# A change to a kernel

A Trainium2 kernel in Tile. Each change is traced through the code before it is run; then its result is given, and at the end why.

## The inputs

From the reference program:

~~~python
kernel_name = 'mk_conv_attn_hybrid_d2_conv_nchw256_68f6f3'
~~~

The reference program's inputs, by name, type and shape:

~~~text
x: float32 [2, 256, 64, 64]
L0_conv_W_in: float32 [256, 512]
L0_conv_conv_w: float32 [256, 4]
L0_conv_conv_b: float32 [256]
L0_conv_W_x: float32 [256, 48]
L0_conv_W_dt: float32 [16, 256]
L0_conv_b_dt: float32 [256]
L0_conv_A_log: float32 [256, 16]
L0_conv_D: float32 [256]
L0_conv_W_out: float32 [256, 256]
L1_attn_ln_gamma: float32 [256]
L1_attn_ln_beta: float32 [256]
L1_attn_f_in_proj_w: float32 [1024, 256]
L1_attn_f_conv_w: float32 [512, 1, 4]
L1_attn_f_conv_b: float32 [512]
L1_attn_f_x_proj_w: float32 [48, 512]
L1_attn_f_dt_proj_w: float32 [512, 16]
L1_attn_f_dt_proj_b: float32 [512]
L1_attn_f_A_log: float32 [512, 16]
L1_attn_f_D: float32 [512]
L1_attn_f_out_proj_w: float32 [256, 512]
L1_attn_b_in_proj_w: float32 [1024, 256]
L1_attn_b_conv_w: float32 [512, 1, 4]
L1_attn_b_conv_b: float32 [512]
L1_attn_b_x_proj_w: float32 [48, 512]
L1_attn_b_dt_proj_w: float32 [512, 16]
L1_attn_b_dt_proj_b: float32 [512]
L1_attn_b_A_log: float32 [512, 16]
L1_attn_b_D: float32 [512]
L1_attn_b_out_proj_w: float32 [256, 512]
L1_ffn_Wr: float32 [256, 8]
L1_ffn_br: float32 [8]
L1_ffn_W1: float32 [8, 256, 256]
L1_ffn_b1: float32 [8, 256]
L1_ffn_g1: float32 [8, 256]
L1_ffn_be1: float32 [8, 256]
L1_ffn_m1: float32 [8, 256]
L1_ffn_v1: float32 [8, 256]
L1_ffn_W2: float32 [8, 256, 256]
L1_ffn_b2: float32 [8, 256]
L1_ffn_g2: float32 [8, 256]
L1_ffn_be2: float32 [8, 256]
L1_ffn_m2: float32 [8, 256]
L1_ffn_v2: float32 [8, 256]
L1_ffn_Wo: float32 [8, 256, 256]
L1_ffn_bo: float32 [8, 256]
~~~

## The kernel

This version passes the check below. Parts that the changes do not touch are left out, as marked.

~~~python
from contextlib import ExitStack
import concourse.bass as bass
import concourse.tile as tile
from concourse import mybir
from concourse.masks import make_identity
from concourse._compat import with_exitstack
F32 = mybir.dt.float32
AF = mybir.ActivationFunctionType
ALU = mybir.AluOpType
AX = mybir.AxisListType
P = 128
NB, C, L = 2, 256, 4096
KC = C // P
T = 512
NCH = L // T
NS = 16
DTR = 16
XC = 64
QN = 8
SG = 4
CG = P // SG
POOL_C = (0, 2, 5)
POOL_HALF = (4, 0)
SUMS = {(0, 0): (-1,), (2, 0): (0, 1), (4, 0): (2, 3), (6, 0): (4,), (7, 0): (5, 6)}
POOL_AT = {0: "b3", 1: "c0 b4", 2: "b5", 3: "c2 b6", 4: "b7", 5: "h4 b8", 6: "c5 b9", 7: "b10"}
HUGE = 1e37
TILES = [(r, col, (col - r) % 2) for r, col in ((0, 0), (1, 1), (0, 1), (1, 0))]
SLOTS = {
# ... lines 29 to 34 left out
AHEAD = 3
AHEAD_SLOTS = dict(x=-7, scale=-5, xs=(-1, 0), conv=(2,), dbc=10, dt=(14, 22), z=(-4, 12))
NARROW_W = {"w_in0": "ew0", "w_in1": "ew1", "w_conv": "eh2"}
FIRST = -60
E = 8
PE_ROOM, PE_BEHIND = 3.8, 2.5
ACT_ROOM, ACT_BEHIND = 2.6, 1.2
V_CW, V_CB, V_DB, V_D, V_A = 0, 4, 5, 6, 7
NV = V_A + NS
M_B, M_G, M_BE, M_M, M_V = range(5)
class Scan:
    def __init__(self, params, din, batch, layer, flip):
        self.params, self.din, self.nj = params, din, din // P
        self.batch, self.layer, self.flip = batch, layer, flip
    def cols(self, c):
        c = NCH - 1 - c if self.flip else c
        return slice(c * T, (c + 1) * T)
class Slots:
    QUEUES = ("sp", "pe", "act", "dve0", "dve", "pool", "pe2")
    def __init__(self):
        self.at = {}
        self.products, self.acts, self.banks = {}, {}, []
    def count(self, slot, products=0, acts=0, banks=()):
        self.products[slot] = self.products.get(slot, 0) + products
        self.acts[slot + 1] = self.acts.get(slot + 1, 0) + acts
        self.banks.extend((slot, slot + n, 1) for n in banks)
    def put(self, slot, queue, fn):
        self.at.setdefault((slot, queue), []).append(fn)
    def run(self, slot, queue):
        for fn in self.at.pop((slot, queue), []):
            fn()
    def run_all(self, first, end):
        for slot in range(first, end):
            for queue in self.QUEUES:
                self.run(slot, queue)
@with_exitstack
def hybrid_kernel(ctx: ExitStack, tc: tile.TileContext, a: dict, out: bass.AP):
    nc = tc.nc
    PSUM = bass.MemoryType.PSUM
    DRAM = bass.MemoryType.DRAM
    const = ctx.enter_context(tc.tile_pool(name="const", bufs=1))
    drp = ctx.enter_context(tc.tile_pool(name="drp", bufs=1, space=DRAM))
    ident = const.tile([P, P], F32, name="ident")
    make_identity(nc, ident)
    columns = const.tile([P, 6], F32, name="columns")
# ... lines 80 to 87 left out
    def in_order():
        ins = nc.cur_bb.bb.instructions
        for x in ins[traced[0] :]:
            if x.engine in tail:
                tc.add_manual_dep(
                    x, tail[x.engine],
                    mybir.DependencyInfo(mybir.DependencyClass.NoSync, mybir.DependencyReason.DATA),
                    reason="in_order",
                )
            tail[x.engine] = x.name
        traced[0] = len(ins)
    t_dram = [drp.tile([P, KC, L], F32, name=f"t_dram{b}") for b in range(NB)]
    n2_dram = [drp.tile([P, NCH, KC, T], F32, name=f"n2_dram{b}") for b in range(NB)]
    nf_dram = [drp.tile([P, NCH, KC, T], F32, name=f"nf_dram{b}") for b in range(NB)]
    sc = const.tile([P, 2, E, KC], F32, name="sc")
    of = const.tile([P, 2, E, KC], F32, name="of")
    wr = const.tile([P, KC, E], F32, name="wr")
    br = const.tile([P, E], F32, name="br")
    early, u_dram, featured = {}, {}, set()
    def rsqrt(dst, src, eps, scale=1.0):
        nc.scalar.activation(dst, src, AF.Ln, bias=eps, scale=scale)
        nc.scalar.activation(dst, dst, AF.Exp, scale=-0.5)
    def over_channels(t):
        return t.rearrange("p (o t) -> p o t", o=1).to_broadcast([P, KC, T])
    with ExitStack() as st:
        wp = st.enter_context(tc.tile_pool(name="wp", bufs=1))
        wk = st.enter_context(tc.tile_pool(name="wk", bufs=1))
        bcp = st.enter_context(tc.tile_pool(name="bcp", bufs=4))
        bcd = st.enter_context(tc.tile_pool(name="bcd", bufs=2, space=DRAM))
        bqp = st.enter_context(tc.tile_pool(name="bqp", bufs=6))
        ps_y = st.enter_context(tc.tile_pool(name="ps_y", bufs=1, space=PSUM))
        ps_d = st.enter_context(tc.tile_pool(name="ps_d", bufs=2, space=PSUM))
        psp = st.enter_context(tc.tile_pool(name="psp", bufs=3, space=PSUM))
        lngb = const.tile([P, 2, KC], F32, name="lngb")
        nc.sync.dma_start(lngb, a["ln_gb"])
        one_row = const.tile([P, 1], F32, name="one_row")
        nc.sync.dma_start(one_row, a["one_row"])
        stack = const.tile([P, CG], F32, name="stack")
# ... lines 126 to 128 left out
        half = const.tile([P, P // 2], F32, name="half")
        nc.vector.tensor_reduce(half, ident.rearrange("p (s c) -> p c s", s=2), AX.X, ALU.add)
        nc.vector.tensor_scalar(half, half, 0.5, None, ALU.mult)
        dbc_rows = const.tile([P, T], F32, name="dbc_rows")
        sl = Slots()
        def load_weights(job, tag, s0):
# ... lines 135 to 137 left out
            def weight(key, home, shape, name):
                if job.layer:
                    w[key] = wp.tile(shape, F32, tag=home, name=f"{name}_{tag}")
                elif key == "dt":
                    w[key] = w["x_dt"][:, nj * XC : nj * XC + shape[1]]
                elif key == "x":
                    w["x_dt"] = wk.tile([P, KC * C], F32, tag="ew2", name=f"{name}_{tag}")
                    w[key] = w["x_dt"][:, : nj * XC].rearrange("p (j n) -> p j n", j=nj)
                else:
                    w[key] = wk.tile(shape, F32, tag=NARROW_W[home], name=f"{name}_{tag}")
            def load_small():
                w["vec"] = wp.tile([P, nj, NV], F32, tag="vec", name=f"vec_{tag}", bufs=2)
                nc.sync.dma_start(w["vec"], job.params["vec"])
            def load_conv():
                weight("conv", "w_conv", [P, nj, 5, P // 2], "w_conv")
                nc.sync.dma_start(w["conv"][:, :, 4, :], job.params["bias"])
            def load_x():
                weight("x", "w_x", [P, nj, XC], "w_x")
                nc.sync.dma_start(w["x"], job.params["W_x"].rearrange("(j p) n -> p j n", p=P))
            def load_dt():
                weight("dt", "w_dt", [XC, job.din], "w_dt")
                for rows in range(0, P if job.layer == 0 else XC, XC):
                    nc.sync.dma_start(w["dt"][rows : rows + XC, :], job.params["W_dt"])
            def load_in(half):
                weight(("in", half), f"w_in{half}", [P, KC, job.din], f"w_in{half}")
                src = job.params["W_in"].rearrange("(k p) n -> p k n", p=P)
                nc.sync.dma_start(w["in", half], src[:, :, half * job.din : (half + 1) * job.din])
            def load_out():
                w["out"] = wp.tile([P, nj, C], F32, tag="w_out", name=f"w_out_{tag}")
                nc.sync.dma_start(w["out"], job.params["W_out"].rearrange("(j p) n -> p j n", p=P))
            def small():
                w["a"] = wp.tile([P, nj, NS], F32, tag="w_a", name=f"w_a_{tag}", bufs=2)
                nc.scalar.activation(w["a"], w["vec"][:, :, V_A:], AF.Exp)
                nc.scalar.mul(w["a"], w["a"], -1.0)
            def halve():
                nc.scalar.mul(w["conv"][:, :, 4, :], w["conv"][:, :, 4, :], 0.5)
            def taps(j):
                for k in range(4):
                    nc.scalar.mul(
                        w["conv"][:, j, k, :], half, w["vec"][:, j, V_CW + k : V_CW + k + 1]
                    )
            def diagonal(j):
                if j == 0:
                    job.diagonal = wp.tile([P, nj, P], F32, tag="w_d", name=f"w_d_{tag}")
                nc.scalar.mul(
                    job.diagonal[:, j, :].rearrange("p (q c) -> p q c", q=SG),
                    ident.rearrange("p (c q) -> p q c", q=SG), w["vec"][:, j, V_D : V_D + 1],
                )
            for j in range(nj):
                sl.put(s0 + 8 * j - 2, "act", lambda j=j: diagonal(j))
            sl.put(s0 - 39, "sp", load_small)
            sl.put(s0 - 31, "act", small)
            sl.put(s0 + 19, "sp", load_out)
            if job is jobs[AHEAD]:
                return
            sl.put(s0 - 34, "sp", load_conv)
            sl.put(s0 - 30, "sp", load_x)
            sl.put(s0 - 26, "sp", load_dt)
            sl.put(s0 - 36, "sp", lambda: load_in(0))
            sl.put(s0 - 24, "sp", lambda: load_in(1))
            sl.put(s0 - 31, "act", halve)
            for j in range(nj):
                sl.put(s0 - 31 + j, "act", lambda j=j: taps(j))
        def start_job(job, tag):
            job.h = wp.tile([P, job.nj, SG, SG], F32, tag="h_state", name=f"h_state_{tag}", bufs=2)
            if job is not jobs[AHEAD]:
                keep(job, "kept", tag)
        def keep(job, home, tag):
            job.kept = wp.tile([P, job.nj, 3], F32, tag=home, name=f"kept_{tag}")
            nc.vector.memset(job.kept, 0.0)
        def stats_of(b):
            st6 = wp.tile([P, KC, NCH, nc.vector.BN_STATS_DIM], F32, tag="st6", name=f"st6_{b}")
            return st6
        def group_norm(st6, jobs_of, tag):
            mv = wk.tile([P, KC, 2], F32, tag="mv", name=f"mv_{tag}")
            for k in range(KC):
                nc.vector.bn_aggr(mv[:, k, :], st6[:, k, :, :].rearrange("p c s -> p (c s)"))
            mean, var = mv[:, :, 0], mv[:, :, 1]
            g16 = wk.tile([P, T], F32, tag="th", name=f"g16_{tag}", bufs=3)
            g16, blk8 = g16[:, : P // 8], g16[:, P : 2 * P]
            nc.vector.tensor_reduce(g16, ident.rearrange("p (g k) -> p g k", k=8), AX.X, ALU.add)
            nc.vector.tensor_scalar(
                blk8.rearrange("p (g k) -> p g k", k=8),
                g16.rearrange("p (g o) -> p g o", o=1).to_broadcast([P, P // 8, 8]),
                1.0 / 8, None, ALU.mult,
            )
            ps = psp.tile([P, T], F32, tag="ps", name=f"gm_{tag}")
            nc.tensor.matmul(ps[:, :KC], blk8, mean, start=True, stop=True)
            dm = wk.tile([P, KC], F32, tag="dm", name=f"dm_{tag}")
            nc.vector.tensor_tensor(dm, mean, ps[:, :KC], ALU.subtract)
            nc.vector.tensor_tensor(dm, dm, dm, ALU.mult)
            nc.vector.tensor_tensor(dm, dm, var, ALU.add)
            nc.tensor.matmul(ps[:, KC : 2 * KC], blk8, dm, start=True, stop=True)
            gs = wp.tile([P, KC], F32, tag="gn_s", name=f"gn_s_{tag}", bufs=2)
            rsqrt(gs, ps[:, KC : 2 * KC], eps5)
            gb = wp.tile([P, KC], F32, tag="gn_b", name=f"gn_b_{tag}", bufs=2)
            nc.vector.scalar_tensor_tensor(gb, ps[:, :KC], -1.0, gs, ALU.mult, ALU.mult)
            jobs_of.gs, jobs_of.gb = gs, gb
        l0 = dict(W_in=a["l0_W_in"], W_x=a["l0_W_x"], W_dt=a["l0_W_dt"], W_out=a["l0_W_out"], vec=a["l0_vec"], bias=a["l0_bias"])
# ... lines 237 to 239 left out
        kinds = [(l0, 256, 0, False), (lf, 512, 1, False), (lb, 512, 1, True)]
        jobs = [Scan(p, d, b, layer, flip) for b in range(NB) for p, d, layer, flip in kinds]
        steps = [(job, c) for job in jobs for c in range(NCH)]
        starts = [sum(8 * job.nj for job, _ in steps[:i]) for i in range(len(steps) + 1)]
        cks = [{} for _ in steps]
        tags = [f"{n}_{c}" for n in range(len(jobs)) for c in range(NCH)]
        def norm(i):
            (job, c), ck, tag, s0 = steps[i], cks[i], tags[i], starts[i]
            s = job.cols(c)
            b = job.batch
            if job is jobs[AHEAD]:
                return
            def alloc():
                ck["nx"] = wk.tile([P, KC, T], F32, tag="nx", name=f"nx_{tag}", bufs=2)
            if job.flip:
                def load():
                    alloc()
                    nc.sync.dma_start(ck["nx"], n2_dram[b][:, NCH - 1 - c, :, :])
                sl.put(s0 - 44, "sp", load)
                return
            def load_x():
                ck["x"] = wk.tile([P, KC, T], F32, tag="x", name=f"x_{tag}")
                src = t_dram[b] if job.layer else a["x"][b].rearrange("(k p) l -> p k l", p=P)
                nc.sync.dma_start(ck["x"], src[:, :, s])
            if job.layer == 0:
                def scale():
                    alloc()
                    for k in range(KC):
                        nc.scalar.activation(
                            ck["nx"][:, k, :], ck["x"][:, k, :], AF.Identity,
                            bias=job.gb[:, k : k + 1], scale=job.gs[:, k : k + 1],
                        )
                sl.put(s0 - 32, "sp", load_x)
                sl.put(s0 - 25, "act", scale)
                return
            def mean():
                ck["ps"] = psp.tile([P, T], F32, tag="ps", name=f"mean_{tag}")
                for k in range(KC):
                    nc.tensor.matmul(
                        ck["ps"], mean_w, ck["x"][:, k, :], start=(k == 0), stop=(k == KC - 1)
                    )
            def centre():
                ck["cen"] = wk.tile([P, KC, T], F32, tag="cen", name=f"cen_{tag}")
                nc.vector.tensor_tensor(ck["cen"], ck["x"], over_channels(ck["ps"]), ALU.subtract)
            def square():
                alloc()
                nc.scalar.activation(ck["nx"], ck["cen"], AF.Square)
            def variance():
                ck["var"] = psp.tile([P, T], F32, tag="ps", name=f"var_{tag}")
                for k in range(KC):
                    nc.tensor.matmul(
                        ck["var"], mean_w, ck["nx"][:, k, :], start=(k == 0), stop=(k == KC - 1)
                    )
            def roots():
                ck["r1"] = psp.tile([P, T], F32, tag="ps", name=f"r1_{tag}")
                rsqrt(ck["r1"], ck["var"], eps5)
                rsqrt(ck["var"], ck["var"], eps10, scale=1.0 + 1e-5)
            def divide():
                nc.vector.tensor_tensor(ck["nx"], ck["cen"], over_channels(ck["r1"]), ALU.mult)
                nc.vector.tensor_tensor(ck["cen"], ck["cen"], over_channels(ck["var"]), ALU.mult)
            def add():
                nc.gpsimd.tensor_tensor(ck["x"], ck["x"], ck["nx"], ALU.add)
            def affine():
                for k in range(KC):
                    nc.scalar.activation(
                        ck["nx"][:, k, :], ck["cen"][:, k, :], AF.Identity,
                        bias=lngb[:, 1, k : k + 1], scale=lngb[:, 0, k : k + 1],
                    )
            def store():
                nc.sync.dma_start(n2_dram[b][:, c, :, :], ck["nx"])
                nc.sync.dma_start(t_dram[b][:, :, s], ck["x"])
            late = 1 if NCH < i < 2 * NCH else 0
            for d, queue, fn in (
                (-48, "sp", load_x), (-44, "pe", mean), (-43, "dve", centre), (-42, "act", square),
                (late - 41, "pe", variance), (late - 40, "act", roots), (late - 39, "dve", divide), (late - 39, "pool", add),
                (-35 if c else -38, "act", affine), (-34, "sp", store),
            ):
                sl.put(s0 + d + (6 if c == 0 else 0), queue, fn)
# ... lines 318 to 323 left out
        def in_proj(job, ck, half, j, name):
            ps = psp.tile([P, T], F32, tag="ps", name=name)
            for k in range(KC):
                rhs = ck["nx"][:, k, ::-1] if job.flip else ck["nx"][:, k, :]
                nc.tensor.matmul(
                    ps, job.matrices["in", half][:, k, j * P : (j + 1) * P], rhs,
                    start=(k == 0), stop=(k == KC - 1),
                )
            return ps
        def prepare(i):
            (job, c), ck, tag, s0 = steps[i], cks[i], tags[i], starts[i]
            nj, at = job.nj, SLOTS[job.nj]
            if NCH < i <= 2 * NCH + 1:
                at = dict(at, xs=(-31, -29, -24, -23), log=-18)
            ahead = job is jobs[AHEAD]
            at_rows = slice(XC, 2 * XC) if ahead else slice(0, XC)
            def of_chunk(key, j, bufs, home):
                if not ahead:
                    ck[key, j] = wk.tile([P, T], F32, tag=key, name=f"{key}_{tag}_{j}", bufs=bufs)
                else:
                    if j == 0:
                        ck[key] = wk.tile([P, KC, T], F32, tag=home, name=f"{key}_{tag}")
                    ck[key, j] = ck[key][:, j, :]
                return ck[key, j]
            def stored(key):
                ck[key, "d"] = drp.tile([P, KC, T], F32, name=f"{key}d_{tag}")
                nc.sync.dma_start(ck[key, "d"], ck[key])
            def loaded(key, j, bufs):
                ck[key, j] = wk.tile([P, T], F32, tag=key, name=f"{key}_{tag}_{j}", bufs=bufs)
                nc.sync.dma_start(ck[key, j], ck[key, "d"][:, j, :])
            def scaled():
                ck["nx"] = wk.tile([P, KC, T], F32, tag="en", name=f"nx_{tag}")
                for k in range(KC):
                    nc.scalar.activation(
                        ck["nx"][:, k, :], ck["x"][:, k, :], AF.Identity,
                        bias=job.gb[:, k : k + 1], scale=job.gs[:, k : k + 1],
                    )
            def load_x():
                ck["x"] = wk.tile([P, KC, T], F32, tag="eh1", name=f"x_{tag}")
                nc.sync.dma_start(
                    ck["x"], a["x"][job.batch].rearrange("(k p) l -> p k l", p=P)[:, :, job.cols(c)]
                )
            def xs(j):
                ps = {}
                def pe():
                    ps[0] = in_proj(job, ck, 0, j, f"xs_{tag}_{j}")
                def act():
                    pair = slice(j // 2 * 2, j // 2 * 2 + 2)
                    if j % 2 == 0:
                        ck["xs", j // 2] = wk.tile([P, 2, T + 3], F32, tag="xs", name=f"xs_{tag}_{j}")
                        nc.scalar.copy(ck["xs", j // 2][:, :, 0:3], job.kept[:, pair, :])
                    nc.scalar.copy(ck["xs", j // 2][:, j % 2, 3:], ps[0])
                    if j % 2:
                        nc.scalar.copy(job.kept[:, pair, :], ck["xs", j // 2][:, :, T:])
                return (0, "pe", pe), (1, "act", act)
            def conv(jp):
                v, th = {}, {}
                def pe():
                    for r in range(2):
                        v[r] = psp.tile([P, T], F32, tag="ps", name=f"conv_{tag}_{jp}{r}")
                    for k in range(5):
                        for r, col, j in TILES:
                            rows = slice(64 * r, 64 * r + 64)
                            nc.tensor.matmul(
                                v[r][64 * col : 64 * col + 64, :], job.matrices["conv"][rows, 2 * jp + j, k, :],
                                ck["xs", jp][rows, j, k : k + T] if k < 4 else one_col[rows, :].to_broadcast([P // 2, T]),
                                start=(k == 0), stop=(k == 4),
                            )
                def act(r):
                    j = 2 * jp + r
                    th[r] = wk.tile([P, T], F32, tag="th", name=f"thx_{tag}_{j}", bufs=3)
                    nc.scalar.activation(th[r], v[r], AF.Tanh)
                def dve(r):
                    j = 2 * jp + r
                    nc.vector.scalar_tensor_tensor(
                        of_chunk("xc", j, 6, "eh1"), th[r], 1.0, v[r], ALU.add, ALU.mult
                    )
                return (
# ... lines 402 to 404 left out
            def x_proj():
                v = {}
                def pe():
                    v["ps"] = psp.tile([P, T], F32, tag="ps", name=f"dbc_{tag}")
                    for j in range(nj):
                        nc.tensor.matmul(
                            v["ps"][at_rows, :], job.matrices["x"][:, j, :], ck["xc", j], start=(j == 0), stop=(j == nj - 1)
                        )
                def act():
                    ck["dbc"] = dbc_rows[at_rows, :]
                    nc.scalar.activation(ck["dbc"], v["ps"][at_rows, :], AF.Identity, bias=one_row[at_rows])
                    ck["bc"] = (
                        drp.tile([2, NS, T], F32, name=f"bcd_{tag}") if ahead
                        else bcd.tile([2, NS, T], F32, tag="bc", name=f"bcd_{tag}")
                    )
                    nc.sync.dma_start(
                        ck["bc"].rearrange("h s t -> (h s) t"), ck["dbc"][DTR + 1 : DTR + 1 + 2 * NS, :]
                    )
                return (0, "pe", pe), (1, "act", act)
            def softplus(j):
                v = {}
                def pe():
                    v["ps"] = psp.tile([P, T], F32, tag="ps", name=f"dt_{tag}_{j}")
                    nc.tensor.matmul(
                        v["ps"], job.matrices["dt"][at_rows, j * P : (j + 1) * P], ck["dbc"], start=True, stop=True
                    )
                def act():
                    v["dt"] = wk.tile([P, T], F32, tag="th", name=f"sp_{tag}_{j}", bufs=3)
                    nc.scalar.activation(v["dt"], v["ps"], AF.Abs)
                    nc.scalar.activation(v["dt"], v["dt"], AF.Exp, scale=-1.0)
                    nc.scalar.activation(v["dt"], v["dt"], AF.Ln, bias=one_col)
                def dve():
                    nc.vector.scalar_tensor_tensor(v["dt"], v["ps"], 0.0, v["dt"], ALU.max, ALU.add)
                def pool():
                    v["xdt"] = wk.tile([P, T], F32, tag="xdt", name=f"xdt_{tag}_{j}", bufs=2)
                    nc.gpsimd.tensor_tensor(v["xdt"], v["dt"], ck["xc", j], ALU.mult)
                def store(key):
                    d = ck["rep", key, j] = (
                        drp.tile([P, T], F32, name=f"{key}d_{tag}_{j}") if ahead
                        else bcd.tile([P, T], F32, tag=f"{key}{j}", name=f"{key}d_{tag}_{j}")
                    )
                    nc.sync.dma_start(d, v[key])
# ... lines 447 to 450 left out
            def gate(j):
                v = {}
                def pe():
                    v["ps"] = in_proj(job, ck, 1, j, f"z_{tag}_{j}")
                def act():
                    v["th"] = wk.tile([P, T], F32, tag="th", name=f"thz_{tag}_{j}", bufs=3)
                    nc.scalar.activation(v["th"], v["ps"], AF.Tanh, scale=0.5)
                def dve():
                    nc.vector.scalar_tensor_tensor(
                        of_chunk("sz", j, 8, "eu"), v["th"], 1.0, v["ps"], ALU.add, ALU.mult
                    )
                return (0, "pe", pe), (1, "act", act), (2, "dve", dve)
            def put(slot, work):
                for d, queue, fn in work:
                    sl.put(s0 + slot + d, queue, fn)
# ... lines 466 to 500 left out
        def at(g):
            i, jp, n = quads[g]
            return i, 2 * jp + n // SG, n % SG
        def load_states(i, h, sg):
            t = bcp.tile([P, T], F32, tag=f"bc{h}", name=f"bc{h}_{tags[i]}_{sg}", bufs=4)
            src = cks[i]["bc"][h, sg * SG : (sg + 1) * SG, :]
            nc.sync.dma_start(
                t, src.rearrange("s (o t) -> o s t", o=1).to_broadcast([CG, SG, T])
            )
            cks[i]["bc", h, sg] = t
        def load_rep(i, key, j):
            t = wk.tile([P, SG, T], F32, tag=f"r{key}", name=f"r{key}_{tags[i]}_{j}", bufs=2)
# ... lines 513 to 523 left out
        def emit_cut(i, j):
            t, job = cks[i]["rdt", j], steps[i][0]
            a0 = cks[i]["a0", j] = wk.tile([P, 2, SG], F32, tag="a0", name=f"a0_{tags[i]}_{j}", bufs=2)
            for k in range(2):
                q = 2 * k + 1
                nc.scalar.activation(
                    a0[:, k, :], job.w["a"][:, j, q * SG : (q + 1) * SG], AF.Exp, scale=t[:, q, 0:1]
                )
            nc.scalar.activation(t[:, 1::2, 0], t[:, 1::2, 0], AF.Identity, scale=0.0, bias=huge)
        def load_later(i):
            for sg, (b, c) in enumerate(((-12, -6), (-10, -2), (-8, -2), (-6, 0))):
                pending.append((starts[i] + b, ("bc",), lambda sg=sg: load_states(i, 0, sg), i))
                pending.append((starts[i] + c, ("bc",), lambda sg=sg: load_states(i, 1, sg), i))
            for j in range(steps[i][0].nj):
                for key, off in (("xdt", (-10, -12)[j % 2]), ("dt", -9)):
                    pending.append(
                        (starts[i] + 8 * j + off, ("rep", key, j), lambda j=j, key=key: load_rep(i, key, j), i)
                    )
            pending.sort(key=lambda p: p[0])
        def flush(slot):
            for p in list(pending):
                if p[0] <= slot and (p[1] if len(p[1]) > 1 else p[1][0]) in cks[p[3]]:
                    pending.remove(p)
                    p[2]()
        def want_b(*gs):
            wanted.extend(g for g in gs if g < nq)
            while wanted:
                i, j, sg = at(wanted[0])
                if ("bc", 0, sg) not in cks[i] or ("rxdt", j) not in cks[i]:
                    break
                emit_b(wanted.pop(0))
        def over_groups(t):
            return t.rearrange("p (o t) -> p o t", o=1).to_broadcast([P, SG, T])
        def emit_b(g):
            i, j, sg = at(g)
            ck = cks[i]
            bq[g] = bqp.tile([P, SG, T], F32, tag="bq", name=f"bq_{g}")
            nc.gpsimd.tensor_tensor(bq[g], ck["rxdt", j], over_groups(ck["bc", 0, sg]), ALU.mult)
        def emit_decay(g, h):
            if g >= nq or ("rdt", at(g)[1]) not in cks[at(g)[0]]:
                return
            emit_join(g, h)
            i, j, sg = at(g)
            da[g, h] = ps_d.tile([P, 2, T], F32, tag="da", name=f"da_{g}_{h}")
            for k in range(2):
                q = 2 * h + k
                nc.scalar.activation(
                    da[g, h][:, k, :], cks[i]["rdt", j][:, q, :], AF.Exp,
                    scale=steps[i][0].w["a"][:, j, q * SG + sg : q * SG + sg + 1],
                )
        def emit_join(g, h):
            i, j, sg = at(g)
            job, c = steps[i]
            q = 2 * h + 1
            if c:
                nc.scalar.activation(
                    bq[g][:, q, 0:1], job.h[:, j, sg, q : q + 1], AF.Identity,
                    scale=cks[i]["a0", j][:, h, sg : sg + 1], bias=bq[g][:, q, 0:1],
                )
        def on_pool(g, h):
            n = quads[g][2]
            return n in POOL_C or (n, h) == POOL_HALF and g // QN % 2
        def emit_scan(g, h):
            i, j, sg = at(g)
            job, c = steps[i]
            d = da[g, h].rearrange("p q t -> p (q t)")
            b = bq[g][:, 2 * h : 2 * h + 2, :].rearrange("p q t -> p (q t)")
            nc.vector.tensor_tensor_scan(
                b if on_pool(g, h) else d, d, b,
                job.h[:, j, sg, 2 * h : 2 * h + 1] if c else 0.0, ALU.mult, ALU.add,
            )
        def emit_times_c(g, h):
            i, j, sg = at(g)
            d, two = da[g, h], slice(2 * h, 2 * h + 2)
            nc.vector.tensor_tensor(
                bq[g][:, two, :], d,
                cks[i]["bc", 1, sg].rearrange("p (o t) -> p o t", o=1).to_broadcast([P, 2, T]), ALU.mult,
            )
        def emit_carry(g, h):
            i, j, sg = at(g)
            d, two = da.pop((g, h)), slice(2 * h, 2 * h + 2)
            if not on_pool(g, h):
                nc.scalar.copy(steps[i][0].h[:, j, sg, two], d[:, :, T - 1])
        def emit_times_c_quad(g, groups=SG):
            i, j, sg = at(g)
            b = bq[g][:, :groups, :]
            nc.gpsimd.tensor_copy(steps[i][0].h[:, j, sg, :groups], b[:, :, T - 1])
            nc.gpsimd.tensor_tensor(
                b, b,
                cks[i]["bc", 1, sg].rearrange("p (o t) -> p o t", o=1).to_broadcast([P, groups, T]), ALU.mult,
            )
        def emit_sum(g):
            i, j, sg = at(g)
            for q in range(SG):
                nc.tensor.matmul(
                    y[i, j][q * CG : (q + 1) * CG, :], stack, bq[g][:, q, :],
                    start=False, stop=(sg == SG - 1),
                )
        def emit_skip(i, j):
            y[i, j] = ps_y.tile([P, T], F32, tag="y", name=f"y_{i}_{j}")
            nc.tensor.matmul(
                y[i, j], steps[i][0].diagonal[:, j, :], cks[i]["xc", j], start=True, stop=False
            )
        def emit_gate(i, j):
            sz = cks[i]["sz", j]
            nc.vector.scalar_tensor_tensor(sz, y.pop((i, j)), 0.5, sz, ALU.mult, ALU.mult)
        def finish(i):
            (job, c), ck, tag = steps[i], cks[i], tags[i]
            s, b = job.cols(c), job.batch
            v = {}
            def load():
                v["x"] = wk.tile([P, KC, T], F32, tag="xr", name=f"xr_{tag}")
                src = t_dram[b] if job.layer else a["x"][b].rearrange("(k p) l -> p k l", p=P)
                nc.sync.dma_start(v["x"], src[:, :, s])
            def over_time(m):
                return v["x"][:, m, ::-1] if job.flip else v["x"][:, m, :]
            def project(m):
                v[m] = psp.tile([P, T], F32, tag="ps", name=f"o_{tag}_{m}")
                nc.tensor.matmul(v[m], ident, over_time(m), start=True, stop=False)
                for j in range(job.nj):
                    nc.tensor.matmul(
                        v[m], job.w["out"][:, j, m * P : (m + 1) * P], ck["sz", j],
                        start=False, stop=(j == job.nj - 1),
                    )
            s0 = starts[i + 1]
            before = steps[i - 1][0].nj if i else 0
            sl.put(max(s0 - (10 if job.nj == 4 else 5), starts[i] + (21 if before == 4 else 0)), "sp", load)
            slots = SLOTS[job.nj]["out"] if i + 1 < len(steps) else (3, 4)
            for slot in slots:
                sl.count(s0 + slot, 1 + job.nj, 1, (1,))
            for m, slot in enumerate(slots):
                sl.put(s0 + slot, "pe", lambda m=m: project(m))
                sl.put(s0 + slot + 1, "act", lambda m=m: nc.scalar.copy(over_time(m), v[m]))
            sl.put(s0 + slot + 2, "sp", lambda: nc.sync.dma_start(t_dram[b][:, :, s], v["x"]))
            if job.flip and i + 1 < len(steps):
                features(b, NCH - 1 - c, v, s0 + slot + 2)
        def features(b, c, v, s0):
            featured.add((b, c))
            def mean():
                v["ps"] = psp.tile([P, T], F32, tag="ps", name=f"fmean_{b}{c}")
                for k in range(KC):
                    nc.tensor.matmul(
                        v["ps"], mean_w, v["x"][:, k, :], start=(k == 0), stop=(k == KC - 1)
                    )
            def centre():
                v["cen"] = wk.tile([P, KC, T], F32, tag="cen", name=f"fcen_{b}{c}")
                nc.vector.tensor_tensor(v["cen"], v["x"], over_channels(v["ps"]), ALU.subtract)
            def square():
                for k in range(KC):
                    v["sq", k] = wk.tile([P, T], F32, tag="th", name=f"fsq_{b}{c}{k}", bufs=3)
                    nc.scalar.activation(v["sq", k], v["cen"][:, k, :], AF.Square)
            def variance():
                v["var"] = psp.tile([P, T], F32, tag="ps", name=f"fvar_{b}{c}")
                for k in range(KC):
                    nc.tensor.matmul(
                        v["var"], mean_w, v["sq", k], start=(k == 0), stop=(k == KC - 1)
                    )
            def divide():
                nc.vector.tensor_tensor(v["cen"], v["cen"], over_channels(v["var"]), ALU.mult)
            for d, queue, fn in (
                (0, "pe", mean), (1, "dve", centre), (2, "act", square), (4, "pe", variance),
                (5, "act", lambda: rsqrt(v["var"], v["var"], eps5)), (6, "dve", divide),
                (7, "sp", lambda: nc.sync.dma_start(nf_dram[b][:, c, :, :], v["cen"])),
            ):
                sl.put(s0 + d, queue, fn)
# ... lines 689 to 692 left out
        def scales():
            v, s0 = {}, starts[2]
            def load():
                v["bn"] = wk.tile([P, T], F32, tag="th", name="bn", bufs=3)
                v["bn"] = v["bn"][:, : 10 * E * KC].rearrange(
                    "p (l n e k) -> p l n e k", l=2, n=5, e=E
                )
                nc.sync.dma_start(v["bn"], a["bn"])
                nc.sync.dma_start(wr, a["Wr"].rearrange("(k p) e -> p k e", p=P))
                nc.sync.dma_start(br, a["br"].to_broadcast([P, E]))
            def shift():
                bn = v["bn"]
                nc.vector.tensor_tensor(sc, sc, bn[:, :, M_G], ALU.mult)
                nc.vector.tensor_tensor(of, bn[:, :, M_B], bn[:, :, M_M], ALU.subtract)
                nc.vector.tensor_tensor(of, of, sc, ALU.mult)
                nc.vector.tensor_tensor(of, of, bn[:, :, M_BE], ALU.add)
                nc.vector.tensor_scalar(wr, wr, 1.0 / NB, None, ALU.mult)
            sl.put(s0 - 17, "sp", load)
            sl.put(s0 - 12, "act", lambda: rsqrt(sc, v["bn"][:, :, M_V], eps3))
            sl.put(s0 - 11, "dve", shift)
        def experts():
            last = 2 * nq + 15
            banks = sorted(sl.banks, key=lambda r: r[0])
            def fits(slot):
                at = sum(b[0] <= slot for b in banks)
                both = banks[:at] + [(slot, slot + 1, 0)] + banks[at:]
                return all(
                    both[k - 3][1] + both[k][2] <= both[k][0] for k in range(max(3, at - 2), min(len(both), at + 4))
                    if at in range(k - 3, k + 1)
                )
            def sums_in(slot):
                n, h = divmod(slot % 16, 2)
                return 1.25 * len(SUMS.get((n, h), ())) + (1 if (n, h) in ((2, 0), (6, 0)) else 0)
            todo = [(at, b, c, e) for at, b, c in sorted(ready) for e in range(E)]
            behind = act_behind = 0.0
            times = [[], [], []]
            def follows(l):
                k, m = divmod(len(times[l]), KC)
                if k == len(todo):
                    return None
                waits = [(l - 1, k * KC + 1, 2)] if l else []
                if m:
                    waits.append((l, k * KC, 0))
                elif k:
                    waits.append((l, k * KC - 1, 6 if l == 0 and todo[k][-1] == 0 else 4))
                    if l < 2:
                        waits.append((l + 1, k * KC - 1, 0))
                if any(n >= len(times[w]) for w, n, _ in waits):
                    return None
                return max([todo[k][0] + 3] + [times[w][n] + d for w, n, d in waits])
            for slot in range(last):
                behind = max(0.0, behind) + sl.products.get(slot, 0) + sums_in(slot) - PE_ROOM
                act_behind = max(0.0, act_behind) + sl.acts.get(slot + 1, 0) - ACT_ROOM
                for l in (2, 1, 1, 0, 0):
                    at = follows(l)
# ... lines 748 to 755 left out
            put = [
                (*item[1:], [times[l][k * KC + m] for l in range(3) for m in range(KC)])
                for k, item in enumerate(todo) if (k + 1) * KC <= len(times[2])
            ]
            emit_experts(put)
        def emit_experts(put):
            ew, before = {}, {}
            def layer(x, dst, l, m, e, key):
                def pe():
                    ps = key["ps", l, m] = psp.tile([P, T], F32, tag="ps", name=f"e{l}{m}_{key['tag']}")
                    for k in range(KC):
                        nc.tensor.matmul(
                            ps, ew[l][:, k, m * P : (m + 1) * P], key[x][:, k, :],
                            start=(k == 0), stop=(k == KC - 1),
                        )
                def act():
                    if dst not in key:
                        key[dst] = wk.tile([P, KC, T], F32, tag=f"e{dst}", name=f"e{dst}_{key['tag']}")
                    if l == 2:
                        nc.scalar.copy(key[dst][:, m, :], key["ps", l, m])
                    else:
                        nc.scalar.activation(
                            key[dst][:, m, :], key["ps", l, m], AF.Relu,
                            bias=of[:, l, e, m : m + 1], scale=sc[:, l, e, m : m + 1],
                        )
                return pe, act
            def load_w(l, e, tag):
                ew[l] = wk.tile([P, KC, C], F32, tag=f"ew{l}", name=f"ew{l}_{tag}")
                nc.sync.dma_start(ew[l], a[("W1", "W2", "Wo")[l]][e].rearrange("(k p) n -> p k n", p=P))
            n = {}
            def load_n(b, c):
                n[b, c] = wk.tile([P, KC, T], F32, tag="en", name=f"en_{b}{c}")
                nc.sync.dma_start(n[b, c], nf_dram[b][:, c, :, :])
            def store(b, c, e, key, by):
                u = u_dram[b, c, e] = drp.tile([P, KC, T], F32, name=f"u_{b}{c}{e}")
                by.dma_start(u, key["u"])
# ... lines 792 to 811 left out
        for q in range(4):
            t = bqp.tile([P, KC, 2, T], F32, tag="bq", name=f"gx_{q}")
# ... lines 814 to 828 left out
        def chunk_stats(n, s0):
            v = {}
            def load():
                v["x"] = wk.tile([P, KC, T], F32, tag="eu", name=f"xst_{n}")
                nc.sync.dma_start(
                    v["x"], a["x"][1].rearrange("(k p) l -> p k l", p=P)[:, :, n * T : (n + 1) * T]
                )
            def stat():
                for k in range(KC):
                    nc.vector.bn_stats(st6[:, k, n, :], v["x"][:, k, :])
            sl.put(s0, "sp", load)
            sl.put(s0 + 4, "dve", stat)
# ... lines 841 to 891 left out
    with ExitStack() as st:
        mw = st.enter_context(tc.tile_pool(name="mw", bufs=1))
        mk = st.enter_context(tc.tile_pool(name="mk", bufs=2))
        ps_o = st.enter_context(tc.tile_pool(name="ps_o", bufs=2, space=PSUM))
        psp = st.enter_context(tc.tile_pool(name="psm", bufs=4, space=PSUM))
# ... lines 897 to 903 left out
        def load_n(i):
            if (0, i) in n:
                return
            for b in range(NB):
                n[b, i] = mk.tile([P, KC, T], F32, tag="n", name=f"n_{i}{b}", bufs=6)
                if (b, i) in featured:
                    src = nf_dram[b][:, i, :, :]
                else:
                    src = t_dram[b][:, :, i * T : (i + 1) * T]
                nc.gpsimd.dma_start(n[b, i], src)
        def layer_norm(i):
            for b in range(NB):
# ... lines 916 to 918 left out
                mean = psp.tile([P, T], F32, tag="ps", name=f"mean_m{i}{b}")
# ... lines 920 to 922 left out
                sq = mk.tile([P, KC, T], F32, tag="u", name=f"sq_{i}{b}", bufs=3)
                nc.scalar.activation(sq, v, AF.Square)
                var = psp.tile([P, T], F32, tag="ps", name=f"var_m{i}{b}")
                for k in range(KC):
                    nc.tensor.matmul(var, mean_w, sq[:, k, :], start=(k == 0), stop=(k == KC - 1))
                r = mk.tile([P, T], F32, tag="r", name=f"r_{i}{b}", bufs=1)
                rsqrt(r, var, eps5)
                nc.vector.tensor_tensor(v, v, over_channels(r), ALU.mult)
        def both(i):
            n["sum", i] = mk.tile([P, KC, T], F32, tag="nm", name=f"nm_{i}", bufs=1)
            nc.gpsimd.tensor_tensor(n["sum", i], n[0, i], n[1, i], ALU.add)
        def logits(i):
            lt = psp.tile([P, q, E], F32, tag="ps", name=f"lt_{i}")
# ... lines 936 to 941 left out
            w = n["w", i] = mk.tile([P, q, E], F32, tag="w", name=f"w_{i}")
# ... lines 943 to 945 left out
            mx = mk.tile([P, q], F32, tag="mx", name=f"mx_{i}")
            nc.vector.tensor_reduce(mx, w, AX.X, ALU.max)
            def over_experts(v):
                return v.rearrange("p (q o) -> p q o", o=1).to_broadcast([P, q, E])
            nc.vector.tensor_tensor(w, w, over_experts(mx), ALU.subtract)
            nc.scalar.activation(w, w, AF.Exp)
            sm = mk.tile([P, q], F32, tag="sm", name=f"sm_{i}")
# ... lines 953 to 955 left out
        def spread(i):
            pt = psp.tile([P, T], F32, tag="ps", name=f"wt_{i}")
            for t in range(q):
                nc.tensor.transpose(pt[:E, t * P : (t + 1) * P], n["w", i][:, t, :], ident)
            wts[i] = mk.tile([E, T], F32, tag="wt", name=f"wts_{i}", bufs=3)
            nc.scalar.copy(wts[i], pt[:E, :])
            w_dram = drp.tile([E, T], F32, name=f"w_dram{i}")
            nc.gpsimd.dma_start(w_dram, wts[i])
            wb[i] = mk.tile([P, E, T], F32, tag="wb", name=f"wb_{i}")
            nc.gpsimd.dma_start(
                wb[i], w_dram.rearrange("e (o t) -> o e t", o=1).to_broadcast([P, E, T])
            )
        def routes(i):
            return [lambda: load_n(i), lambda: layer_norm(i), lambda: both(i), lambda: logits(i), lambda: spread(i)]
        def load_x(i):
            for b in range(NB):
                x[b, i] = mk.tile([P, KC, T], F32, tag="x", name=f"x_{i}{b}", bufs=6)
                nc.sync.dma_start(x[b, i], t_dram[b][:, :, i * T : (i + 1) * T])
        def bias(i):
            bi = mk.tile([P, KC, T], F32, tag="bi", name=f"bi_{i}", bufs=1)
            for m in range(KC):
                ps = psp.tile([P, T], F32, tag="ps", name=f"bi_{i}_{m}")
                nc.tensor.matmul(ps, bo[:, m * P : (m + 1) * P], wts[i], start=True, stop=True)
                nc.scalar.copy(bi[:, m, :], ps)
            for b in range(NB):
                nc.gpsimd.tensor_tensor(x[b, i], x[b, i], bi, ALU.add)
        def add_early(b, i, e):
            u = mk.tile([P, KC, T], F32, tag="u", name=f"u_{b}{i}_{e}", bufs=3)
            nc.sync.dma_start(u, u_dram[b, i, e])
            nc.vector.tensor_tensor(u, u, over_channels(wb[i][:, e, :]), ALU.mult)
            nc.vector.tensor_tensor(x[b, i], x[b, i], u, ALU.add)
        def store(b, i):
            nc.sync.dma_start(
                out[b].rearrange("(k p) l -> p k l", p=P)[:, :, i * T : (i + 1) * T], x[b, i]
            )
        def sums(i):
            work = [lambda: load_x(i), lambda: bias(i)]
            for b in range(NB):
                work += [lambda b=b, e=e: add_early(b, i, e) for e in range(first[b, i])]
                if first[b, i] == E:
                    work.append(lambda b=b: store(b, i))
            return work
        bo = mw.tile([E, C], F32, name="bo")
        we = {}
        order = sorted(range(E), key=lambda e: e < first[NB - 1, rest[0]])
        def load_w(name, e):
            we[name, e] = mw.tile([P, KC, C], F32, name=f"{name}_{e}")
            nc.sync.dma_start(we[name, e], a[name][e].rearrange("(k p) n -> p k n", p=P))
        def layer(x, l, e, tag):
            h = mk.tile([P, KC, T], F32, tag=f"h{l}", name=f"h{l}_{tag}", bufs=2 + 2 * l)
            for m in range(KC):
                ps = psp.tile([P, T], F32, tag="ps", name=f"hp{l}_{tag}_{m}")
# ... lines 1008 to 1017 left out
        def weigh(b, i, e, h):
            nc.vector.tensor_tensor(h, h, over_channels(wb[i][:, e, :]), ALU.mult)
        def last_layer(b, i, e, h):
            begins, ends = (e == [p[2] for p in pairs if p[:2] == (b, i)][k] for k in (0, -1))
            if begins:
                y[b, i] = ps_o.tile([P, KC, T], F32, tag="y", name=f"y_{i}{b}")
# ... lines 1024 to 1037 left out
        for at, i in enumerate(rest):
# ... lines 1039 to 1062 left out
        waiting = []
        done = {i: 0 for i in rest}
        count = {i: sum(p[1] == i for p in pairs) for i in rest}
        for at, (b, i, e) in enumerate(pairs):
# ... lines 1067 to 1077 left out
            waiting.append((b, i, e, h))
            if len(waiting) > 3:
                last_layer(*waiting.pop(0))
            done[i] += 1
# ... lines 1082 to 1090 left out
def kernel(**inputs):
# ... lines 1092 to 1095 left out
    def parts(v):
        v = v.reshape(-1, P, *v.shape[1:])
        return np.ascontiguousarray(np.swapaxes(v, 0, 1))
    def tiled(din):
        o = np.empty(din, np.int64)
        for jp in range(din // (2 * P)):
            for r, col, j in TILES:
                at, of = (2 * jp + r) * P + 64 * col, (2 * jp + j) * P + 64 * r
                o[at : at + 64] = np.arange(of, of + 64)
        return o
    def summed(din):
        return tiled(din).reshape(-1, CG, SG).swapaxes(1, 2).reshape(-1)
    def z_last(w):
        din = w.shape[1] // 2
        return np.concatenate([w[:, :din], w[:, din:][:, summed(din)]], axis=1)
    def vec(conv_w, conv_b, dt_b, D, A_log):
        o = tiled(len(D))
        conv_b, dt_b, D, A_log = conv_b[o], dt_b[o], D[o], A_log[summed(len(D))]
        cols = [conv_w.reshape(-1, 4), conv_b[:, None], dt_b[:, None], D[:, None]]
        nj = A_log.shape[0] // P
        decay = A_log.reshape(nj, SG, CG, NS // SG, SG).transpose(2, 4, 0, 1, 3).reshape(P, nj, NS)
        return np.concatenate([parts(np.concatenate(cols, axis=1)), decay], axis=2)
    def x_cols(w):
        w = w[tiled(w.shape[0])]
        o = np.zeros((w.shape[0], XC), w.dtype)
        o[:, :DTR] = w[:, :DTR]
        o[:, DTR + 1 : DTR + 1 + 2 * NS] = w[:, DTR:]
        return o
    def dt_rows(w, b):
        w, b = w[:, tiled(w.shape[1])], b[tiled(w.shape[1])]
        o = np.zeros((XC, w.shape[1]), w.dtype)
        o[:DTR] = w
        o[DTR] = b
        return o
    arrays = {"x": g["x"].reshape(NB, C, L)}
    def bias_row(b):
        o = np.zeros((P, len(b) // P, P // 2), b.dtype)
        o[:: P // 2] = b.reshape(-1, 2, P // 2).transpose(1, 0, 2)
        return o
# ... lines 1135 to 1162 left out
    aps = {
        k[3:]: nc.dram_tensor(k, v.shape, mybir.dt.from_np(v.dtype), kind="ExternalInput").ap()
        for k, v in arrays.items()
    }
    out = nc.dram_tensor("out_0", (NB, C, L), F32, kind="ExternalOutput").ap()
# ... lines 1168 to 1172 left out
~~~

## The check

Each version is built for the chip and then run in the instruction-level simulator with its race detector on. The run must end, and the outputs must be finite and agree with the reference within bounds. A version can fail by a data race, a semaphore race, a deadlock, NaN or inf, wrong values, a read of memory that it has not written, or a refusal by the build. The simulator fills memory that was never written with NaN and refuses most reads of bytes that still belong to an earlier tile. Tile gives a tile its slot at its first write; tiles of one tag take their slots in the order in which the code first writes them, while other ready work may be reordered; a deadlock over slots is found when the kernel is built. The race detector takes semaphore waits and drains, with what follows from them, as order. Queue order serves between TensorE's matmuls and transposes, except in the row-tile case below; on another engine it does not order a compute instruction's write after an earlier compute instruction's read, whatever the distance. It also counts as data races, when nothing orders them, two engines on one PSUM bank and 32-partition quadrant, reads included; two matmuls from different row tiles of one tiling mode into one bank and quadrant; and two Pool instructions in which different Q7 cores both read or both write the same 16 partitions, the cores being counted from each operand's start partition. A wait on an engine's compute instruction covers its earlier compute instructions. Most reads of SBUF or PSUM bytes last written under another tensor's name are refused, padding included.

## Change 1, to the kernel above

~~~diff
--- before.py
+++ after.py
@@ -279,11 +279,10 @@
                         ck["ps"], mean_w, ck["x"][:, k, :], start=(k == 0), stop=(k == KC - 1)
                     )
             def centre():
-                ck["cen"] = wk.tile([P, KC, T], F32, tag="cen", name=f"cen_{tag}")
-                nc.vector.tensor_tensor(ck["cen"], ck["x"], over_channels(ck["ps"]), ALU.subtract)
+                nc.vector.tensor_tensor(ck["x"], ck["x"], over_channels(ck["ps"]), ALU.subtract)
             def square():
                 alloc()
-                nc.scalar.activation(ck["nx"], ck["cen"], AF.Square)
+                nc.scalar.activation(ck["nx"], ck["x"], AF.Square)
             def variance():
                 ck["var"] = psp.tile([P, T], F32, tag="ps", name=f"var_{tag}")
                 for k in range(KC):
@@ -295,19 +294,18 @@
                 rsqrt(ck["r1"], ck["var"], eps5)
                 rsqrt(ck["var"], ck["var"], eps10, scale=1.0 + 1e-5)
             def divide():
-                nc.vector.tensor_tensor(ck["nx"], ck["cen"], over_channels(ck["r1"]), ALU.mult)
-                nc.vector.tensor_tensor(ck["cen"], ck["cen"], over_channels(ck["var"]), ALU.mult)
+                nc.vector.tensor_tensor(ck["nx"], ck["x"], over_channels(ck["r1"]), ALU.mult)
+                nc.vector.tensor_tensor(ck["x"], ck["x"], over_channels(ck["var"]), ALU.mult)
             def add():
-                nc.gpsimd.tensor_tensor(ck["x"], ck["x"], ck["nx"], ALU.add)
+                nc.gpsimd.dma_start(t_dram[b][:, :, s], ck["nx"], accum_op=ALU.add)
             def affine():
                 for k in range(KC):
                     nc.scalar.activation(
-                        ck["nx"][:, k, :], ck["cen"][:, k, :], AF.Identity,
+                        ck["nx"][:, k, :], ck["x"][:, k, :], AF.Identity,
                         bias=lngb[:, 1, k : k + 1], scale=lngb[:, 0, k : k + 1],
                     )
             def store():
                 nc.sync.dma_start(n2_dram[b][:, c, :, :], ck["nx"])
-                nc.sync.dma_start(t_dram[b][:, :, s], ck["x"])
             late = 1 if NCH < i < 2 * NCH else 0
             for d, queue, fn in (
                 (-48, "sp", load_x), (-44, "pe", mean), (-43, "dve", centre), (-42, "act", square),
@@ -647,8 +645,8 @@
                     )
             s0 = starts[i + 1]
             before = steps[i - 1][0].nj if i else 0
-            sl.put(max(s0 - (10 if job.nj == 4 else 5), starts[i] + (21 if before == 4 else 0)), "sp", load)
-            slots = SLOTS[job.nj]["out"] if i + 1 < len(steps) else (3, 4)
+            sl.put(max(s0 - (2 if job.flip else 10 if job.nj == 4 else 5), starts[i] + (21 if before == 4 else 0)), "sp", load)
+            slots = SLOTS[2 if i == AHEAD * NCH - 1 else job.nj]["out"] if i + 1 < len(steps) else (3, 4)
             for slot in slots:
                 sl.count(s0 + slot, 1 + job.nj, 1, (1,))
             for m, slot in enumerate(slots):
@@ -666,7 +664,7 @@
                         v["ps"], mean_w, v["x"][:, k, :], start=(k == 0), stop=(k == KC - 1)
                     )
             def centre():
-                v["cen"] = wk.tile([P, KC, T], F32, tag="cen", name=f"fcen_{b}{c}")
+                v["cen"] = v["x"]
                 nc.vector.tensor_tensor(v["cen"], v["x"], over_channels(v["ps"]), ALU.subtract)
             def square():
                 for k in range(KC):
~~~

### Trace

1. Hunks in order.
 - `norm.centre`/`square`: the tile of tag "cen" goes; the centred value is written over `ck["x"]` (tag "x", [128, 2, 512], one slot).
 - `norm.divide`/`add`/`affine`/`store`: both products now read `ck["x"]`. The Pool add becomes a Pool-queue DMA that accumulates `ck["nx"]` into `t_dram[b][:, :, s]`. The plain store of `ck["x"]` into `t_dram` is removed.
 - `finish`: for flipped jobs the load of `v["x"]` (tag "xr", one slot) moves to `s0 - 2`. Step i = 23 takes `SLOTS[2]["out"]` instead of `SLOTS[4]["out"]`.
 - `features.centre`: `v["cen"]` becomes an alias of `v["x"]`, so "xr" now lives until the `nf_dram` store.

2. Values in `norm`. Before: x in SBUF, cen = x − mean, nx = cen·r1, x + nx stored, then cen·var goes to the affine. Now: `mean` reads x, `centre` overwrites it with cen, `square` puts cen² in nx, and `variance` reads nx. `divide` writes nx = cen·r1, then x = cen·var. `affine` turns x into nx, and `n2_dram` receives nx. The untouched x is still in `t_dram`, because `load_x` took it from there for layer 1, so the accumulate gives x + cen·r1. The sum is the same. The layer-0 branch returns before this code and reads only `a["x"]`, so it is not affected.

3. Does the accumulate read nx before the affine replaces it? Put slots: `(late - 39, "dve", divide)`, `(late - 39, "pool", add)`, affine at -35, or -38 when c = 0. QUEUES lists dve, then pool, and `late` is at most 1. For i = 9: divide and add at s0-38, affine at s0-35. For i = 8: `late` is 0, all shifted by 6, so divide and add at -33, affine at -32. For i = 15 the figures are those of i = 9. The DMA is traced before the affine, and Tile makes the affine's write wait for the DMA's read of nx. The DMA waits for the DVE product the same way.

4. Is the operand legal? Per-element accumulate during DMA belongs to SWDGE, as the Trainium skill's DMA page states, and this one is issued by `nc.gpsimd`. Source and destination are both [128, 2, 512] F32, with no cast. Each destination element is named once: partition, k, and a run of 512 columns. PSUM is not touched. The outermost size is 128.

5. Can the accumulate meet another access to the same `t_dram` bytes? The same page warns that nothing holds the bytes between its read and its write. Accesses to chunk s of batch b, up to the first load after the accumulate:
 - layer-0 `finish` stores it;
 - `load_x` reads it at -48;
 - the accumulate follows at -39;
 - `finish` of the same layer-1 step loads it at `s0 - 10` with s0 = starts[i+1], that is starts[i]+22.

 Each pair is traced in that order on one DRAM tile, and Tile's access history puts a semaphore between them. The load's dependency also reaches the accumulate through nx. Neighbouring chunks are disjoint column ranges. For i = 8 the accumulate is at 128-33 = 95 and step 0's store lies near 16 plus its out slot, long before. For i = 15, starts = 128+7·32 = 352: the accumulate is at 314 and step 7's store is near 128 plus its out slot.

6. Slot of tag "x". The tile used to be held until the store at -34; its last reader is now the affine at -35 (c > 0). The next `load_x` is at s0+32-48 = s0-16. It is held no longer than before. "nx" has two slots and is still released after the gates' `in_proj` matmuls, and on that tile the affine now waits for the DMA. That DMA sits on Pool behind instructions traced earlier, so no cycle is formed through it unless one of those waits for a slot that is freed only behind it.

7. `features` in place. The `t_dram` store of `v["x"]` is put at `s0 + slot + 2` on "sp". `mean` has the same slot on "pe", and `centre` is one slot later on "dve". The store is thus traced before the overwrite, and the WAR wait covers it. `square` reads `v["cen"]` = cen, `divide` scales it, and the last store sends it to `nf_dram`. No printed line reads `v["x"]` as the residual after that; lines 689 to 692 are left out.

8. Question: can a later "xr" load come ahead of the `nf_dram` store on the SP queue while that tile is still held? It would be a deadlock. With L the last out slot, the nf store is at starts[i+1]+L+2+7. SLOTS is left out, but the passing code bounds it: successive nj = 4 steps loaded "xr" at starts[i+1]+22, and the previous tile's SP store at starts[i+1]+L+2 had to precede it, so L ≤ 20. The nf store is then at most +29, while the flipped load is now at +30. For i = 17, starts[17] = 416: step 16's nf store is at most 445, and step 17's load is at 446. It closes for steps 16 to 22 and 40 to 46.

9. Transition i = 23 → 24. Starts[24] = 128+16·32 = 640. Step 24 has nj = 2 and `before` = 4, so its load is at max(656-5, 640+21) = 661. The old SLOTS[4] value could give 640+29 = 669, too late, hence the special case. Bound for SLOTS[2]: step 25 loads at 672-5 = 667 and step 24's store at 656+L+2 had to precede it, so L ≤ 9. The nf store of step 23 is at most 640+9+9 = 658, before 661. It closes. For i = 39 → 40 the earlier step is not flipped and makes no features. Step 47 uses (3, 4) and calls no features; its load is at s0-2, before `project` at s0+3.

10. Does the moved load still precede `project`, and is `t_dram` ready? The load is at s0-2, `project` at s0+slot with slots not negative if the nj = 4 list follows the tail of the gates; the list itself is not printed. Step 16 reads chunk 7, written by step 15 at starts[16]+L+2 ≤ 384+22 = 406; its load is at 414. That order is right.

11. Step 23 projecting at the nj = 2 slots: is `sz` for j = 3 gated by then? The last quads of a step end at starts[i+1] for either nj: `on_pool`, SUMS and `slot % 16` count in 16-slot groups. The final sum (-1) falls in the next group's slot 0. SLOTS[2]["out"] already works for the same offset at steps 0 to 7, among them step 7, whose successor has nj = 4. The emission loop is left out, so this rests on the 16-slot pattern.

12. PSUM tag "ps" has 3 banks. Step 23's projections and feature tiles move to other slots around 640. Each projection is released by the copy one slot later, and `variance` is released by `divide` two slots later. Fewer than three feature tiles are live together. Neighbouring PE work of `prepare` and the bank counts of `features` are partly left out, so a full count is impossible. `sl.count` uses the same `slots`, so experts are placed around the projections.

13. Space only shrinks: tag "cen", 4 KiB, has no printed user left. `experts` timing depends on `ready`, filled in left-out lines.

14. Weighing: values, DRAM order and "xr" lifetimes close. The riskiest new access is the accumulate into `t_dram`, closed by trace order, by Tile's waits on the DRAM tile, and by the finish load at starts[i]+22. Residual risk is a bank or slot cycle near step 23 in lines not printed. The forecast is a pass.

Verdict before the run: it passes the check (chance of passing: 80 in 100).

### Result

The version passed the check. It also gave the right result on a Trainium2 chip.

## Why change 1 passed

A near version deadlocked:

~~~text
DeadlockException: Deadlock detected!
Tile xr_3_0_13755 (needed by I-13756, InstDMACopy from kernel.py::635) is waiting for a slot of tag 'xr' of pool 'wk' (bufs=1); all of that tag's slots are held by xr_2_7_13312.
If the tiles on a line above must be live at the same time, raise bufs= for their tag or give some of them another tag.
  line 1166, in kernel: with tile.TileContext(nc) as tc:
~~~

From that version to this one:

~~~diff
--- before.py
+++ after.py
@@ -647,5 +647,5 @@
             before = steps[i - 1][0].nj if i else 0
             sl.put(max(s0 - (2 if job.flip else 10 if job.nj == 4 else 5), starts[i] + (21 if before == 4 else 0)), "sp", load)
-            slots = SLOTS[job.nj]["out"] if i + 1 < len(steps) else (3, 4)
+            slots = SLOTS[2 if i == AHEAD * NCH - 1 else job.nj]["out"] if i + 1 < len(steps) else (3, 4)
             for slot in slots:
                 sl.count(s0 + slot, 1 + job.nj, 1, (1,))
~~~

The change makes `v["cen"] = v["x"]`, so the one slot of tag "xr" stays held until the `nf_dram` store at starts[i+1] + L + 9, with L the last "out" slot. Before, it was free after the `t_dram` store at starts[i+1] + L + 2 and the read by `centre` at starts[i+1] + L + 3.

The tight place is step 23, the last flipped step of batch 0. Step 24 has nj = 2, and the later flipped load does not help it: max(656 - 5, 640 + 21) = 661. The line that keeps it right is `slots = SLOTS[2 if i == AHEAD * NCH - 1 else job.nj]["out"]`. Steps 24 and 25 of the passing kernel imply L at most 9 for nj = 2, so the feature store comes by 640 + 18 = 658, before 661.

The near version differs only there. With `SLOTS[job.nj]`, its message names `xr_3_0` waiting while `xr_2_7` holds the only slot: steps 24 and 23. That list is left out, but the message fits a feature store at 640 + L + 9 put after the load at 661, which takes L of 13 or more if `finish` is called in step order (at 12 both fall in slot 661, the store put first). The load then waits for a slot whose release depends on a store traced behind it.

Inside the flipped jobs, the load at `s0 - 2`, which is starts[i] + 30, follows the previous feature store, at most starts[i] + 29. The rule, slots granted in written order, comes from the check; the message names only the waiting load and the slot's holder, and `in_order` keeps the store behind the load on SP.

The trace in hindsight. The forecast was right. Step 9 decided it, with step 8 for the flipped pairs: it named the transition from step 23 to 24 and the same line before the near run was known. One number in it is false: "The old SLOTS[4] value could give 640+29 = 669". In the kernel before the change, step 23's `t_dram` store at 640 + L + 2 already had to come by 661, so L is at most 19 and the feature store at most 668. The near run confirms that the old slots were too late. Steps 8 and 9 bound SLOTS, which is left out. Step 11 rested on a guessed 16-slot pattern, and step 12 left the PSUM count open; the pass settles both for this build, and it shows the accumulate of steps 3 to 5 ordered.

To carry over. When an alias lengthens the life of a tile in a tag with one slot, compare its new last use with the next tile's first write at every step, and above all where the step type changes and the load follows another formula.
